# A change to a kernel

A Trainium2 kernel in Tile. Each change is traced through the code before it is run; then its result is given, and at the end why.

## The kernel

This version passes the check below. Lines that stand in the diff are not repeated here, as marked.

~~~python
from contextlib import ExitStack
import concourse.bass as bass
import concourse.tile as tile
from concourse import mybir
from concourse.bass import ts
from concourse.masks import make_identity
from concourse._compat import with_exitstack
F32 = mybir.dt.float32
BF16 = mybir.dt.bfloat16
I32 = mybir.dt.int32
I8 = mybir.dt.int8
AF = mybir.ActivationFunctionType
ALU = mybir.AluOpType
AX = mybir.AxisListType
PSUM = bass.MemoryType.PSUM
DRAM = bass.MemoryType.DRAM
P = 128
CLIP = 10.0
EPS = 1e-5
SLOPE = 0.2
FAR = -(2.0**127)
ABOVE, NONE = 64.0, -128.0
@with_exitstack
def tile_adj_attention__then__gat(
# ... lines 25 to 38 stand in the diff
    W: bass.AP,
    a: bass.AP,
    out: bass.AP,
):
    nc = tc.nc
    B, N, F = x.shape
    H, D = 4, 64
    CHUNK = 256
    KC = F // P
    NT = N // P
    IB = 512
# ... lines 50 to 62 stand in the diff
    nc.vector.tensor_copy(ident_h, ident)
    ones = const.tile([P, P], F32, name="ones")
# ... lines 65 to 220 stand in the diff
                            kT[h * D : (h + 1) * D, hp, ts(c, P)],
                            qT[h * D : (h + 1) * D, hp, :],
# ... lines 223 to 378 stand in the diff
        )
    args.append(nc.dram_tensor("out_0_dram", arrays["in_x_dram"].shape, F32, kind="ExternalOutput").ap())
    with tile.TileContext(nc) as tc:
        tile_adj_attention__then__gat(tc, *args)
    r = _run(nc, [arrays], core_ids=[0])
    return r.results[0]["out_0_dram"]
~~~

## The check

Each version is built for the chip and then run in the instruction-level simulator with its race detector on. The run must end, and the outputs must be finite and agree with the reference within bounds. A version can fail by a data race, a semaphore race, a deadlock, NaN or inf, wrong values, a read of memory that it has not written, or a refusal by the build. The simulator fills memory that was never written with NaN and refuses most reads of bytes that still belong to an earlier tile. Tile gives a tile its slot at its first write; tiles of one tag take their slots in the order in which the code first writes them, while other ready work may be reordered; a deadlock over slots is found when the kernel is built.

## Change 1, to the kernel above

~~~diff
--- before.py
+++ after.py
@@ -25,14 +25,16 @@
     ctx: ExitStack,
     tc: tile.TileContext,
     x: bass.AP,
+    xT: bass.AP,
     adj: bass.AP,
-    Wq: bass.AP,
+    adjT: bass.AP,
+    WqT: bass.AP,
     bq: bass.AP,
-    Wk: bass.AP,
+    WkT: bass.AP,
     bk: bass.AP,
-    Wv: bass.AP,
+    WvT: bass.AP,
     bv: bass.AP,
-    Wo: bass.AP,
+    WoT: bass.AP,
     bo: bass.AP,
     gamma: bass.AP,
     beta: bass.AP,
@@ -50,13 +52,22 @@
     NIB = N // IB
     TPB = IB // P
     NPAIR = H // 2
-    CPT = CHUNK // P
+    NCH = N // CHUNK
     DH = D // 2
+    HT = NT // 2
+    HN = N // 2
     QSCALE = 1.0 / D**0.5
     const = ctx.enter_context(tc.tile_pool(name="const", bufs=1))
     dram = ctx.enter_context(tc.tile_pool(name="dram", bufs=1, space=DRAM))
-    ps_2 = ctx.enter_context(tc.tile_pool(name="ps_2", bufs=3, space=PSUM))
+    dram3 = ctx.enter_context(tc.tile_pool(name="dram3", bufs=3, space=DRAM))
+    ps_s = ctx.enter_context(tc.tile_pool(name="ps_s", bufs=2, space=PSUM))
+    ps_u = ctx.enter_context(tc.tile_pool(name="ps_u", bufs=1, space=PSUM))
     ps_m = ctx.enter_context(tc.tile_pool(name="ps_m", bufs=2, space=PSUM))
+    one = ctx.enter_context(tc.tile_pool(name="one", bufs=1))
+    two = ctx.enter_context(tc.tile_pool(name="two", bufs=2))
+    three = ctx.enter_context(tc.tile_pool(name="three", bufs=3))
+    eight = ctx.enter_context(tc.tile_pool(name="eight", bufs=8))
+    ctx.enter_context(tc.manual_schedule())
     ident = const.tile([P, P], F32, name="ident")
     make_identity(nc, ident)
     ident_h = const.tile([P, P], BF16, name="ident_h")
@@ -65,156 +76,434 @@
     nc.vector.memset(ones, 1.0)
     nhalf = const.tile([P, TPB], F32, name="nhalf")
     nc.vector.memset(nhalf, -0.5)
+    shifts = const.tile([P, 3], F32, name="shifts")
+    nc.vector.memset(shifts[:, 0:1], -CLIP)
+    nc.vector.memset(shifts[:, 1:2], NONE)
+    nc.vector.memset(shifts[:, 2:3], -1.0)
+    def load_w(name, w):
+        t = const.tile([P, KC, F], F32, name=f"WT_{name}")
+        nc.sync.dma_start(out=t, in_=w.rearrange("(k p) o -> p k o", p=P))
+        return t
+    def load_c(name, v):
+        t = const.tile([P, KC], F32, name=name)
+        nc.sync.dma_start(out=t, in_=v.rearrange("(k p) -> p k", p=P))
+        return t
+    def xT_tile(b, ib, name):
+        t = three.tile([P, KC, IB], F32, tag="xT", name=f"xT_{name}{b}_{ib}")
+        nc.sync.dma_start(out=t, in_=xT[b, :, ts(ib, IB)].rearrange("(k p) n -> p k n", p=P))
+        return t
+    WT = {"k": load_w("k", WkT)}
+    first_xT = [xT_tile(0, ib, "k") for ib in range(2)]
+    WT["q"] = load_w("q", WqT)
+    bk_c = load_c("bk_c", bk)
+    bq_c = load_c("bq_c", bq)
+    nc.vector.tensor_scalar_mul(bq_c, bq_c, QSCALE)
+    mask = [dram.tile([NIB, 2, P, HT, IB], I8, name=f"mask{n}") for n in range(2)]
+    far = dram.tile([NT, 2, P, HN], BF16, name="far")
+    def mask_block(n, ib, hf, name):
+        t = two.tile([P, HT, IB], I8, tag=f"mask{n}", name=f"mk{n}_{name}")
+        nc.sync.dma_start(out=t, in_=mask[n][ib, hf])
+        return t
+    def raw_block(ib, hf, pieces):
+        raw = one.tile([P, HT, IB], I32, tag="wh", name=f"raw{ib}_{hf}")
+        w = HT // pieces
+        for i in range(pieces):
+            c0 = hf * HT + i * w
+            nc.sync.dma_start(
+                out=raw[:, ts(i, w), :],
+                in_=adjT[c0 * P : (c0 + w) * P, ts(ib, IB)].rearrange("(c p) q -> p c q", p=P),
+            )
+        return raw
+    def make_mask(n, m, raw, ib, hf, i, w):
+        r = slice(i, i + w)
+        nc.vector.tensor_scalar(m[:, r, :], raw[:, r, :], 0.0, None, (ALU.not_equal, ALU.is_gt)[n])
+        if n == 1:
+            for c in range(i, i + w):
+                t = hf * HT + c - ib * TPB
+                if 0 <= t < TPB:
+                    nc.vector.tensor_max(m[:, c, ts(t, P)], m[:, c, ts(t, P)], ident_h)
+        lo, hi = ((-CLIP, CLIP), (NONE, ABOVE))[n]
+        nc.scalar.activation(m[:, r, :], m[:, r, :], AF.Identity, bias=shifts[:, n : n + 1], scale=hi - lo)
+    def masks_made():
+        raw, m0 = first_raw, first_m0
+        for ib in range(NIB):
+            for hf in range(2):
+                if (ib, hf) != (0, 0):
+                    raw = raw_block(ib, hf, 1)
+                    m0 = two.tile([P, HT, IB], I8, tag="mask0", name=f"mk0_0_{ib}_{hf}")
+                    blocks0[ib, hf] = m0
+                    yield
+                    for i in range(0, HT, 4):
+                        make_mask(0, m0, raw, ib, hf, i, 4)
+                        yield
+                nc.sync.dma_start(out=mask[0][ib, hf], in_=m0)
+                m1 = two.tile([P, HT, IB], I8, tag="mask1", name=f"mb1_{ib}_{hf}")
+                for i in range(0, HT, 4):
+                    make_mask(1, m1, raw, ib, hf, i, 4)
+                    yield
+                nc.sync.dma_start(out=mask[1][ib, hf], in_=m1)
+    def far_made():
+        for it in range(NT):
+            raw = one.tile([P, N], I32, tag="sj_row", name=f"rawf{it}")
+            nc.sync.dma_start(out=raw, in_=adj[ts(it, P), :])
+            yield
+            yield
+            for hf in range(2):
+                fb = two.tile([P, HN], BF16, tag="fb", name=f"mf{it}_{hf}")
+                nc.vector.tensor_scalar(fb, raw[:, ts(hf, HN)], 0.0, None, ALU.is_gt)
+                t = it - hf * HT
+                if 0 <= t < HT:
+                    nc.vector.tensor_max(fb[:, ts(t, P)], fb[:, ts(t, P)], ident_h)
+                nc.vector.tensor_scalar(fb, fb, -1.0, -FAR, ALU.add, ALU.mult)
+                nc.sync.dma_start(out=far[it, hf], in_=fb)
+                yield
+    first_raw = raw_block(0, 0, 4)
+    first_xT.append(xT_tile(0, 2, "k"))
+    WT["v"] = load_w("v", WvT)
+    WT["o"] = load_w("o", WoT)
+    bv_c = load_c("bv_c", bv)
     def row_bc(name, v):
         t = const.tile([P, F], F32, name=name)
         nc.sync.dma_start(out=t, in_=v.partition_broadcast(P))
         return t
-    bv_bc = row_bc("bv_bc", bv)
     bo_bc = row_bc("bo_bc", bo)
     gamma_bc = row_bc("gamma_bc", gamma)
     beta_bc = row_bc("beta_bc", beta)
-    bk_c = const.tile([P, KC], F32, name="bk_c")
-    nc.sync.dma_start(out=bk_c, in_=bk.rearrange("(k p) -> p k", p=P))
-    bq_c = const.tile([P, KC], F32, name="bq_c")
-    nc.sync.dma_start(out=bq_c, in_=bq.rearrange("(k p) -> p k", p=P))
-    nc.vector.tensor_scalar_mul(bq_c, bq_c, QSCALE)
-    mask0 = const.tile([P, NT, N], I8, name="mask0")
-    mask1 = const.tile([P, NT, N], I8, name="mask1")
-    far = dram.tile([NT, P, N], BF16, name="far")
-    WT = {}
     W_aug = const.tile([P, KC, F + 2], F32, name="W_aug")
-    a_rep = {}
-    with tc.tile_pool(name="setup", bufs=2) as setup:
-        for name, w in (("q", Wq), ("k", Wk), ("v", Wv), ("o", Wo)):
-            wn = setup.tile([P, KC, F], F32, tag="wn", name=f"wn_{name}")
-            if name == "o":
-                by_half = w.rearrange("(o p) (h k m) -> p o k h m", p=P, h=H, k=2)
-                for o in range(KC):
-                    for k in range(2):
-                        nc.sync.dma_start(
-                            out=wn[:, o, ts(k, P)].rearrange("p (h m) -> p h m", h=H), in_=by_half[:, o, k]
+    nc.sync.dma_start(out=W_aug[:, :, 0:F], in_=W.rearrange("(k p) o -> p k o", p=P))
+    a_bc = []
+    for n in range(2):
+        t = one.tile([P, F], F32, tag=("hx", "ex")[n], name=f"a_bc{n}")
+        nc.sync.dma_start(out=t, in_=a[n * F : (n + 1) * F, :].rearrange("f o -> (f o)").partition_broadcast(P))
+        a_bc.append(t)
+    def weights_made():
+        for n in range(2):
+            for k in range(KC):
+                wa = one.tile([P, F], F32, tag="hr", name=f"wa{n}_{k}")
+                nc.vector.tensor_mul(wa, W_aug[:, k, 0:F], a_bc[n])
+                nc.vector.reduce_sum(W_aug[:, k, F + n : F + n + 1], wa, axis=AX.X)
+            yield
+        pb = ps_m.tile([P, F], F32, tag="m", name="pb")
+        for k in range(KC):
+            rep = one.tile([P, P], F32, tag="hr", name=f"bvr{k}")
+            nc.vector.tensor_scalar(rep, ones, bv_c[:, k : k + 1], None, ALU.mult)
+            nc.tensor.matmul(pb, rep, WT["o"][:, k, :], start=(k == 0), stop=(k == KC - 1))
+        nc.vector.scalar_tensor_tensor(bo_bc, pb, float(NCH), bo_bc, ALU.mult, ALU.add)
+    def proj_T(dst, name, xt, bias, scale, tag):
+        for o in range(NPAIR):
+            pm = ps_m.tile([P, IB], F32, tag="m", name=f"p{tag}_{o}")
+            for k in range(KC):
+                nc.tensor.matmul(pm, WT[name][:, k, ts(o, P)], xt[:, k, :], start=(k == 0), stop=(k == KC - 1))
+            nc.scalar.activation(dst[:, o, :], pm, AF.Identity, bias=bias[:, o : o + 1], scale=scale)
+    def make_kT(b, tiles):
+        kT = one.tile([P, NPAIR, N], F32, tag="kT", name=f"kT{b}")
+        for ib in range(NIB):
+            proj_T(kT[:, :, ts(ib, IB)], "k", tiles[ib], bk_c, 1.0, f"k{b}_{ib}")
+            if len(tiles) < NIB:
+                tiles.append(xT_tile(b, len(tiles), "k"))
+        return kT
+    def make_v(b, tiles):
+        v = one.tile([P, NT, F], F32, tag="v", name=f"v{b}")
+        for ib in range(NIB):
+            for t2 in range(TPB // 2):
+                pv = ps_m.tile([P, 2, F], F32, tag="m", name=f"pv{b}_{ib}_{t2}")
+                for j in range(2):
+                    for k in range(KC):
+                        nc.tensor.matmul(
+                            pv[:, j, :],
+                            tiles[ib][:, k, ts(2 * t2 + j, P)],
+                            WT["v"][:, k, :],
+                            start=(k == 0),
+                            stop=(k == KC - 1),
                         )
-            else:
-                nc.sync.dma_start(out=wn, in_=w.rearrange("(o p) i -> p o i", p=P))
-            pt = ps_m.tile([P, KC, F], F32, tag="m", name=f"pw_{name}")
-            for k in range(KC):
-                for o in range(KC):
-                    nc.tensor.transpose(pt[:, k, ts(o, P)], wn[:, o, ts(k, P)], ident)
-            WT[name] = const.tile([P, KC, F], F32, name=f"WT_{name}")
-            nc.vector.tensor_copy(WT[name], pt)
-        nc.sync.dma_start(out=W_aug[:, :, 0:F], in_=W.rearrange("(k p) o -> p k o", p=P))
-        for n in range(2):
-            a_bc = setup.tile([P, F], F32, tag="a_bc", name=f"a_bc{n}")
-            nc.sync.dma_start(
-                out=a_bc, in_=a[n * F : (n + 1) * F, :].rearrange("f o -> (f o)").partition_broadcast(P)
-            )
-            for k in range(KC):
-                wa = setup.tile([P, F], F32, tag="wa", name=f"wa{n}_{k}")
-                nc.vector.tensor_mul(wa, W_aug[:, k, 0:F], a_bc)
-                nc.vector.reduce_sum(W_aug[:, k, F + n : F + n + 1], wa, axis=AX.X)
-        for name, n, s in (("i", 0, 1.0), ("i2", 0, SLOPE), ("j", 1, 1.0)):
-            a_rep[name] = const.tile([P, KC, P], F32, name=f"a_rep_{name}")
-            for k in range(KC):
-                nc.vector.tensor_scalar(
-                    a_rep[name][:, k, :], ones, W_aug[:, k, F + n : F + n + 1], s, ALU.mult, ALU.mult
-                )
-        for it in range(NT):
-            araw = setup.tile([P, N], I32, tag="araw", name=f"araw{it}")
-            nc.sync.dma_start(out=araw, in_=adj[ts(it, P), :])
-            e0 = setup.tile([P, N], BF16, tag="e0", name=f"e0_{it}")
-            nc.vector.tensor_scalar(e0, araw, 0.0, None, ALU.not_equal)
-            e1 = setup.tile([P, N], BF16, tag="e1", name=f"e1_{it}")
-            nc.vector.tensor_scalar(e1, araw, 0.0, None, ALU.is_gt)
-            nc.vector.tensor_max(e1[:, ts(it, P)], e1[:, ts(it, P)], ident_h)
-            fb = setup.tile([P, N], BF16, tag="fb", name=f"fb{it}")
-            nc.vector.tensor_scalar(fb, e1, -1.0, -FAR, ALU.add, ALU.mult)
-            nc.sync.dma_start(out=far[it], in_=fb)
-            for g in range(2):
-                half = NT // 2
-                for e, m, hi, lo in ((e0, mask0, CLIP, -CLIP), (e1, mask1, ABOVE, NONE)):
-                    pt = ps_m.tile([P, half, P], BF16, tag="m", name=f"pm{it}_{g}")
-                    for c in range(half):
-                        nc.tensor.transpose(pt[:, c, :], e[:, ts(g * half + c, P)], ident_h)
-                    to = m[:, ts(g, half), ts(it, P)]
-                    nc.vector.tensor_scalar(to, pt, hi - lo, lo, ALU.mult, ALU.add)
-    big = ctx.enter_context(tc.tile_pool(name="big", bufs=1))
-    xp = ctx.enter_context(tc.tile_pool(name="xp", bufs=5))
-    wp = ctx.enter_context(tc.tile_pool(name="wp", bufs=2))
-    rp = ctx.enter_context(tc.tile_pool(name="rp", bufs=1))
-    ep = ctx.enter_context(tc.tile_pool(name="ep", bufs=4))
-    sp = ctx.enter_context(tc.tile_pool(name="sp", bufs=3))
+                nc.scalar.copy(v[:, ib * TPB + 2 * t2 : ib * TPB + 2 * t2 + 2, :], pv)
+            if len(tiles) < NIB:
+                tiles.append(xT_tile(b, len(tiles), "v"))
+        return v
+    def make_qT(b, ib, xt):
+        qT = one.tile([P, NPAIR, IB], F32, tag="qT", name=f"qT{b}_{ib}")
+        proj_T(qT, "q", xt, bq_c, QSCALE, f"q{b}_{ib}")
+        return qT
     def stats(src, name):
-        st = sp.tile([P, TPB, 6], F32, tag="st", name=f"st_{name}")
-        mv = sp.tile([P, TPB, 2], F32, tag="mv", name=f"mv_{name}")
+        st = two.tile([P, TPB, 6], F32, tag="st", name=f"st_{name}")
+        mv = two.tile([P, TPB, 2], F32, tag="mv", name=f"mv_{name}")
         for t in range(TPB):
             nc.vector.bn_stats(st[:, t, :], src[:, t, :])
             nc.vector.bn_aggr(mv[:, t, :], st[:, t, :])
-        rstd = sp.tile([P, TPB], F32, tag="rstd", name=f"rstd_{name}")
+        rstd = two.tile([P, TPB], F32, tag="rstd", name=f"rstd_{name}")
         nc.vector.tensor_scalar_add(rstd, mv[:, :, 1], EPS)
         nc.gpsimd.tensor_tensor(rstd, rstd, nhalf, ALU.pow)
         return mv, rstd
-    def normalize(dst, src, name):
-        mv, rstd = stats(src, name)
+    def normalize(dst, mv, rstd):
         for t in range(TPB):
             nc.vector.tensor_scalar(
-                dst[:, t, :], src[:, t, :], mv[:, t, 0:1], rstd[:, t : t + 1], ALU.subtract, ALU.mult
+                dst[:, t, :], dst[:, t, :], mv[:, t, 0:1], rstd[:, t : t + 1], ALU.subtract, ALU.mult
             )
-    def transposed(xs, name):
-        xT = big.tile([P, KC, N], F32, tag="xT", name=name)
-        for ib in range(NIB):
-            for k in range(KC):
-                pt = ps_m.tile([P, TPB, P], F32, tag="m", name=f"p_{name}_{ib}_{k}")
-                for t in range(TPB):
-                    nc.tensor.transpose(pt[:, t, :], xs[ib][:, t, ts(k, P)], ident)
-                nc.scalar.copy(xT[:, k, ts(ib, IB)], pt.rearrange("p t c -> p (t c)"))
-        return xT
     def bc_rows(v):
         return v.unsqueeze(1).to_broadcast([P, TPB, F])
-    for b in range(B):
-        xs = []
-        for ib in range(NIB):
-            xt = xp.tile([P, TPB, F], F32, tag="x", name=f"x{b}_{ib}")
-            nc.sync.dma_start(out=xt, in_=x[b, ts(ib, IB), :].rearrange("(t p) f -> p t f", p=P))
-            xs.append(xt)
-        xT = transposed(xs, f"xT{b}")
-        kT = big.tile([P, NPAIR, N], F32, tag="kT", name=f"kT{b}")
-        for ib in range(NIB):
-            for o in range(NPAIR):
-                pk = ps_m.tile([P, IB], F32, tag="m", name=f"pk{b}_{ib}_{o}")
-                for k in range(KC):
-                    nc.tensor.matmul(
-                        pk, WT["k"][:, k, ts(o, P)], xT[:, k, ts(ib, IB)], start=(k == 0), stop=(k == KC - 1)
-                    )
-                nc.scalar.activation(kT[:, o, ts(ib, IB)], pk, AF.Identity, bias=bk_c[:, o : o + 1])
-        v = big.tile([P, NT, F + 1], F32, tag="v", name=f"v{b}")
-        for c2 in range(NT // 2):
-            pv = ps_m.tile([P, 2, F], F32, tag="m", name=f"pv{b}_{c2}")
+    h_d = dram.tile([B, NIB, P, TPB, F], F32, name="h_d")
+    hT_d = dram.tile([B, NIB, P, KC, IB], F32, name="hT_d")
+    fin_done = [0] * B
+    fins = []
+    def fin(b, ib, ctxT):
+        xt = one.tile([P, TPB, F], F32, tag="x", name=f"x{b}_{ib}")
+        nc.sync.dma_start(out=xt, in_=x[b, ts(ib, IB), :].rearrange("(t p) f -> p t f", p=P))
+        yield
+        y = one.tile([P, TPB, F], F32, tag="y", name=f"y{b}_{ib}")
+        nc.gpsimd.tensor_add(y, xt, bc_rows(bo_bc))
+        nc.gpsimd.tensor_add(xt, xt, bc_rows(beta_bc))
+        for t2 in range(TPB // 2):
+            po = ps_m.tile([P, 2, F], F32, tag="m", name=f"po{b}_{ib}_{t2}")
             for j in range(2):
                 for k in range(KC):
                     nc.tensor.matmul(
-                        pv[:, j, :],
-                        xT[:, k, ts(2 * c2 + j, P)],
-                        WT["v"][:, k, :],
+                        po[:, j, :],
+                        ctxT[:, k, ts(2 * t2 + j, P)],
+                        WT["o"][:, k, :],
                         start=(k == 0),
                         stop=(k == KC - 1),
                     )
-            nc.vector.tensor_add(
-                v[:, ts(c2, 2), 0:F], pv, bv_bc.unsqueeze(1).to_broadcast([P, 2, F])
+            nc.vector.tensor_add(y[:, ts(t2, 2), :], po, y[:, ts(t2, 2), :])
+        mv, rstd = stats(y, f"a{b}_{ib}")
+        yield
+        normalize(y, mv, rstd)
+        nc.gpsimd.tensor_mul(y, y, bc_rows(gamma_bc))
+        nc.gpsimd.tensor_add(y, y, xt)
+        yield
+        mv, rstd = stats(y, f"b{b}_{ib}")
+        yield
+        normalize(y, mv, rstd)
+        nc.sync.dma_start(out=h_d[b, ib], in_=y)
+        yield
+        hT = three.tile([P, KC, IB], F32, tag="xT", name=f"hT{b}_{ib}")
+        for k in range(KC):
+            pt = ps_m.tile([P, TPB, P], F32, tag="m", name=f"pt{b}_{ib}_{k}")
+            for t in range(TPB):
+                nc.tensor.transpose(pt[:, t, :], y[:, t, ts(k, P)], ident)
+            nc.scalar.copy(hT[:, k, :], pt.rearrange("p t c -> p (t c)"))
+        nc.sync.dma_start(out=hT_d[b, ib], in_=hT)
+        fin_done[b] += 1
+    def maxima(b, ib, st):
+        mx = two.tile([P, TPB], F32, tag="mx", name=f"mx{b}_{ib}")
+        m2 = two.tile([P, 2, TPB], F32, tag="m2", name=f"m2{b}_{ib}")
+        fbs = []
+        def fb_load(n):
+            t, hf = n // 2, n % 2
+            fb = two.tile([P, HN], BF16, tag="fb", name=f"fb{b}_{ib}_{n}")
+            nc.sync.dma_start(out=fb, in_=far[ib * TPB + t, hf])
+            fbs.append(fb)
+        fb_load(0)
+        fb_load(1)
+        yield
+        yield
+        for t in range(TPB):
+            for hf in range(2):
+                fb = fbs[2 * t + hf]
+                nc.vector.tensor_tensor_reduce(
+                    out=fb,
+                    in0=st["sj_row"][:, ts(hf, HN)],
+                    in1=fb,
+                    scale=1.0,
+                    scalar=2 * FAR * 0.999,
+                    op0=ALU.add,
+                    op1=ALU.max,
+                    accum_out=m2[:, hf, t : t + 1],
+                )
+                if 2 * t + hf + 2 < 2 * TPB:
+                    fb_load(2 * t + hf + 2)
+            yield
+        s_i = st["sij"][:, ts(ib, TPB), 0]
+        nc.vector.tensor_max(mx, m2[:, 0, :], m2[:, 1, :])
+        nc.vector.tensor_add(mx, mx, s_i)
+        nc.vector.scalar_tensor_tensor(mx, mx, SLOPE, mx, ALU.mult, ALU.max)
+        nc.vector.tensor_sub(m2[:, 0, :], s_i, mx)
+        nc.vector.scalar_tensor_tensor(m2[:, 1, :], s_i, SLOPE, mx, ALU.mult, ALU.subtract)
+        pt = ps_m.tile([2 * TPB, P], F32, tag="m", name=f"pab{b}_{ib}")
+        nc.tensor.transpose(pt, m2.rearrange("p n t -> p (n t)"), ident)
+        rows = two.tile([2 * TPB, P], F32, tag="rows", name=f"abr{b}_{ib}")
+        nc.scalar.copy(rows, pt)
+        ab_d = dram3.tile([2 * TPB, P], F32, tag="ab_d", name=f"ab_d{b}_{ib}")
+        nc.sync.dma_start(out=ab_d, in_=rows)
+        yield
+        ab = two.tile([P, 2, IB], F32, tag="ab", name=f"ab{b}_{ib}")
+        nc.sync.dma_start(
+            out=ab.rearrange("p n q -> p (n q)"),
+            in_=ab_d.rearrange("r c -> (r c)").partition_broadcast(P),
+        )
+        st["ab"][ib] = ab
+        yield
+        yield
+    def fin1(b, ib, hx, acc):
+        hr = one.tile([P, TPB, F], F32, tag="hr", name=f"hr{b}_{ib}")
+        nc.sync.dma_start(out=hr, in_=h_d[b, ib])
+        yield
+        pr = ps_m.tile([P, TPB], F32, tag="m", name=f"pr{b}_{ib}")
+        for t in range(TPB):
+            nc.tensor.matmul(pr[:, t : t + 1], acc[:, ts(t, P)], ones[:, 0:1], start=True, stop=True)
+        r = two.tile([P, TPB], F32, tag="r1", name=f"r1{b}_{ib}")
+        nc.vector.reciprocal(r, pr)
+        for t in range(TPB):
+            nc.vector.tensor_scalar(hx[:, t, :], hx[:, t, :], r[:, t : t + 1], 1.0, ALU.mult, ALU.add)
+        ex = one.tile([P, TPB, F], F32, tag="ex", name=f"ex{b}_{ib}")
+        nc.scalar.activation(ex, hx, AF.Exp, bias=shifts[:, 2:3])
+        yield
+        nc.vector.scalar_tensor_tensor(hx, ex, 1.0, hx, ALU.min, ALU.max)
+        nc.gpsimd.tensor_add(hx, hx, hr)
+        yield
+        mv, rstd = stats(hx, f"c{b}_{ib}")
+        yield
+        normalize(hx, mv, rstd)
+        nc.sync.dma_start(out=out[b, ts(ib, IB), :].rearrange("(t p) f -> p t f", p=P), in_=hx)
+    def product(us, w, wh, c):
+        for t in range(TPB):
+            nc.tensor.matmul(
+                us[:, t, :], w[:, ts(t, P)], wh[:, c, :], start=(c == 0 and t % 2 == 0), stop=(c == NT - 1)
             )
-        for ib in range(NIB):
-            qT = wp.tile([P, NPAIR, IB], F32, tag="q", name=f"qT{b}_{ib}")
-            for o in range(NPAIR):
-                pq = ps_m.tile([P, IB], F32, tag="m", name=f"pq{b}_{ib}_{o}")
-                for k in range(KC):
-                    nc.tensor.matmul(
-                        pq, WT["q"][:, k, ts(o, P)], xT[:, k, ts(ib, IB)], start=(k == 0), stop=(k == KC - 1)
-                    )
-                nc.scalar.activation(qT[:, o, :], pq, AF.Identity, bias=bq_c[:, o : o + 1], scale=QSCALE)
-            ctxT = wp.tile([P, 2, IB], F32, tag="ctx", name=f"ctxT{b}_{ib}")
-            def scores(c):
-                es = []
+    def layer1():
+        late = None
+        for b in range(B):
+            while fin_done[b] < NIB or late:
+                if late:
+                    late()
+                    late = None
+                yield "beat"
+            hts = {}
+            def ht_load(ib):
+                t = three.tile([P, KC, IB], F32, tag="xT", name=f"hTl{b}_{ib}")
+                nc.sync.dma_start(out=t, in_=hT_d[b, ib])
+                hts[ib] = t
+            ht_load(0)
+            yield "beat"
+            wh = one.tile([P, NT, F], F32, tag="wh", name=f"wh{b}")
+            sij = two.tile([P, NT, 2], F32, tag="sij", name=f"sij{b}")
+            for ib in range(NIB):
+                if ib + 1 < NIB:
+                    ht_load(ib + 1)
+                for t in range(TPB):
+                    pw = ps_m.tile([P, F + 2], F32, tag="m", name=f"pw{b}_{ib}_{t}")
+                    for k in range(KC):
+                        nc.tensor.matmul(
+                            pw, hts[ib][:, k, ts(t, P)], W_aug[:, k, :], start=(k == 0), stop=(k == KC - 1)
+                        )
+                    nc.scalar.copy(wh[:, ib * TPB + t, :], pw[:, 0:F])
+                    nc.scalar.copy(sij[:, ib * TPB + t, :], pw[:, F : F + 2])
+                yield "beat"
+            sj = two.tile([P, 2, NT], F32, tag="sj", name=f"sj{b}")
+            nc.vector.tensor_copy(sj[:, 0, :], sij[:, :, 1])
+            nc.vector.tensor_scalar_mul(sj[:, 1, :], sij[:, :, 1], SLOPE)
+            pt = ps_m.tile([NT, P], F32, tag="m", name=f"psj{b}")
+            nc.tensor.transpose(pt, sj[:, 0, :], ident)
+            rows = two.tile([NT, P], F32, tag="rows", name=f"sjr{b}")
+            nc.scalar.copy(rows, pt)
+            sj_d = dram3.tile([NT, P], F32, tag="sj_d", name=f"sj_d{b}")
+            nc.sync.dma_start(out=sj_d, in_=rows)
+            sj_row = one.tile([P, N], F32, tag="sj_row", name=f"sj_row{b}")
+            nc.sync.dma_start(out=sj_row, in_=sj_d.rearrange("r c -> (r c)").partition_broadcast(P))
+            st = {"sij": sij, "sj_row": sj_row, "ab": {}}
+            for _ in maxima(b, 0, st):
+                yield "beat"
+            for ib in range(NIB):
+                nxt = maxima(b, ib + 1, st) if ib + 1 < NIB else iter(())
+                ab = st["ab"][ib]
+                mk = mask_block(1, ib, 0, f"{b}_{ib}_0")
+                mks = [mk, None]
+                us = None
+                acc = None
+                ws = {}
+                for c in range(NT):
+                    if c == 1:
+                        mks[1] = mask_block(1, ib, 1, f"{b}_{ib}_1")
+                    z = two.tile([P, IB], F32, tag="z", name=f"z{b}_{ib}_{c}")
+                    nc.scalar.activation(z, ab[:, 1, :], AF.Identity, bias=sj[:, 1, c : c + 1])
+                    nc.vector.scalar_tensor_tensor(z, ab[:, 0, :], sj[:, 0, c : c + 1], z, ALU.add, ALU.max)
+                    nc.vector.tensor_tensor(z, z, mks[c // HT][:, c % HT, :], ALU.min)
+                    w = three.tile([P, IB], F32, tag="w", name=f"w{b}_{ib}_{c}")
+                    nc.scalar.activation(w, z, AF.Exp)
+                    ws[c] = w
+                    if c == 1:
+                        acc = two.tile([P, IB], F32, tag="acc", name=f"acc{b}_{ib}")
+                        nc.gpsimd.tensor_add(acc, ws[0], ws[1])
+                    elif c:
+                        nc.gpsimd.tensor_add(acc, acc, w)
+                    if late:
+                        late()
+                        late = None
+                    if c:
+                        if c == 1:
+                            us = ps_u.tile([P, TPB, F], F32, tag="us", name=f"us{b}_{ib}")
+                        product(us, ws.pop(c - 1), wh, c - 1)
+                    if c >= 2:
+                        next(nxt, None)
+                    yield "step"
+                for _ in nxt:
+                    yield "beat"
+                def late(b=b, ib=ib, us=us, acc=acc, w=ws.pop(NT - 1), wh=wh):
+                    product(us, w, wh, NT - 1)
+                    hx = one.tile([P, TPB, F], F32, tag="hx", name=f"hx{b}_{ib}")
+                    nc.scalar.copy(hx, us)
+                    fins.append(fin1(b, ib, hx, acc))
+        if late:
+            late()
+    l1 = layer1()
+    l1_live = True
+    agenda = {}
+    beat = 0
+    credit = 0.0
+    RATE = 1.25
+    def at(when, fn):
+        agenda.setdefault(when, []).append(fn)
+    def side(steps):
+        nonlocal l1_live, credit
+        credit = min(credit + steps, 2.0)
+        while l1_live:
+            what = next(l1, None)
+            if what is None:
+                l1_live = False
+            elif what == "step":
+                credit -= 1.0
+                if credit >= 1.0:
+                    continue
+            break
+        for fn in agenda.pop(beat, []):
+            fn()
+        for g in list(fins):
+            if next(g, g) is g:
+                fins.remove(g)
+    first_m0 = two.tile([P, HT, IB], I8, tag="mask0", name="mk0_0_0_0")
+    blocks0 = {(0, 0): first_m0}
+    kT = make_kT(0, first_xT)
+    for i in range(0, HT, 2):
+        make_mask(0, first_m0, first_raw, 0, 0, i, 2)
+    qT = make_qT(0, 0, xT_tile(0, 0, "q"))
+    fins.append(weights_made())
+    fins.append(masks_made())
+    fins.append(far_made())
+    prev = None
+    v = None
+    total = B * NIB * NCH
+    mk0 = {}
+    for J in range(total + 1):
+        b, ib, j = J // (NIB * NCH), J // NCH % NIB, J % NCH
+        live = J < total
+        if live and j == 0:
+            ctxT = one.tile([P, 2, IB], F32, tag="ctx", name=f"ctxT{b}_{ib}")
+        cur = {"b": b, "ib": ib, "j": j, "es": [], "ctxT": ctxT, "v": None, "name": f"{b}_{ib}_{j}"}
+        for half in range(2):
+            c = 2 * j + half
+            if live:
+                if c % HT == 0:
+                    if b == 0:
+                        mk = blocks0[ib, c // HT]
+                    else:
+                        mk = mk0.pop((b, ib, c // HT))
+                if c % HT == 1:
+                    n = (b * NIB + ib) * 2 + c // HT + 1
+                    nb, nib, nhf = n // (2 * NIB), n // 2 % NIB, n % 2
+                    if 0 < nb < B:
+                        mk0[nb, nib, nhf] = mask_block(0, nib, nhf, f"{nb}_{nib}_{nhf}")
+                scs = []
                 for hp in range(NPAIR):
-                    sc = ps_2.tile([P, 2, IB], F32, tag="two", name=f"sc{b}_{ib}_{hp}_{c}")
+                    sc = ps_s.tile([P, 2, IB], F32, tag="sc", name=f"sc{b}_{ib}_{c}_{hp}")
                     for h in range(2):
                         nc.tensor.matmul(
                             sc[:, h, :],
@@ -223,156 +512,111 @@
                             start=True,
                             stop=True,
                         )
-                    cap = mask0[:, c, ts(ib, IB)].unsqueeze(1).to_broadcast([P, 2, IB])
-                    nc.vector.scalar_tensor_tensor(sc, sc, -CLIP, cap, ALU.max, ALU.min)
-                    e = ep.tile([P, 2, IB], F32, tag="e", name=f"e{b}_{ib}_{hp}_{c}")
-                    nc.scalar.activation(e, sc, AF.Exp)
-                    es.append(e)
-                return es
-            ud = {}
-            def values(c, es):
-                j, first, last = c // CPT, c % CPT == 0, c % CPT == CPT - 1
-                if first:
-                    ud["u"] = ps_2.tile([P, 2, IB], F32, tag="two", name=f"u{b}_{ib}_{j}")
-                    ud["d"] = ps_m.tile([P, IB], F32, tag="m", name=f"d{b}_{ib}_{j}")
-                u, d = ud["u"], ud["d"]
-                for part in range(3):
-                    for h in range(H):
-                        rows = slice(h * DH, (h + 1) * DH)
-                        f0 = h * D + part * DH
-                        nc.tensor.matmul(
-                            u[rows, part, :] if part < 2 else d[rows, :],
-                            v[:, c, f0 : f0 + DH] if part < 2 else ones[:, 0:DH],
-                            es[h // 2][:, h % 2, :],
-                            start=first,
-                            stop=last,
+                    scs.append(sc)
+                cap = mk[:, c % HT, :].unsqueeze(1).to_broadcast([P, 2, IB])
+                for hp in range(NPAIR):
+                    nc.vector.scalar_tensor_tensor(scs[hp], scs[hp], -CLIP, cap, ALU.max, ALU.min)
+                for hp in range(NPAIR):
+                    e = eight.tile([P, 2, IB], F32, tag="e", name=f"e{b}_{ib}_{c}_{hp}")
+                    nc.scalar.activation(e, scs[hp], AF.Exp)
+                    cur["es"].append(e)
+            if prev is not None:
+                if half == 0:
+                    prev["un"] = three.tile([P, 2, IB], F32, tag="un", name=f"un{prev['name']}")
+                for part in ((0,), (1, 2))[half]:
+                    m = ps_m.tile([P, IB], F32, tag="m", name=f"u{prev['name']}_{part}")
+                    for i in range(2):
+                        pc = 2 * prev["j"] + i
+                        for h in range(H):
+                            f0 = h * D + part * DH
+                            nc.tensor.matmul(
+                                m[h * DH : (h + 1) * DH, :],
+                                prev["v"][:, pc, f0 : f0 + DH] if part < 2 else ones[:, 0:DH],
+                                prev["es"][2 * i + h // 2][:, h % 2, :],
+                                start=(i == 0),
+                                stop=(i == 1),
+                            )
+                    if part < 2:
+                        nc.scalar.copy(prev["un"][:, part, :], m)
+                    else:
+                        ds = two.tile([P, IB], F32, tag="ds", name=f"ds{prev['name']}")
+                        nc.scalar.copy(ds, m)
+                        dc = two.tile([P, IB // DH], F32, tag="dc", name=f"dc{prev['name']}")
+                        nc.sync.dma_start(
+                            out=dc, in_=ds.rearrange("(h m) (n w) -> h m n w", m=DH, n=DH)[:, 0, :, :]
                         )
-                if last:
-                    r = rp.tile([P, IB], F32, tag="r", name=f"r{b}_{ib}_{j}")
-                    nc.vector.reciprocal(r, d)
-                    r2 = r.unsqueeze(1).to_broadcast([P, 2, IB])
-                    if j == 0:
-                        nc.vector.tensor_mul(ctxT, u, r2)
-                    else:
-                        un = wp.tile([P, 2, IB], F32, tag="un", name=f"un{b}_{ib}_{j}")
-                        nc.vector.tensor_mul(un, u, r2)
-                        nc.gpsimd.tensor_add(ctxT, ctxT, un)
-            pending = []
-            for c in range(NT):
-                pending.append((c, scores(c)))
-                if len(pending) > 1:
-                    values(*pending.pop(0))
-            for args in pending:
-                values(*args)
-            y = wp.tile([P, TPB, F], F32, tag="y", name=f"y{b}_{ib}")
-            for t2 in range(TPB // 2):
-                po = ps_m.tile([P, 2, F], F32, tag="m", name=f"po{b}_{ib}_{t2}")
-                for j in range(2):
-                    for k in range(KC):
-                        nc.tensor.matmul(
-                            po[:, j, :],
-                            ctxT[:, k, ts(2 * t2 + j, P)],
-                            WT["o"][:, k, :],
-                            start=(k == 0),
-                            stop=(k == KC - 1),
-                        )
-                nc.vector.tensor_add(y[:, ts(t2, 2), :], po, xs[ib][:, ts(t2, 2), :])
-            nc.gpsimd.tensor_add(y, y, bc_rows(bo_bc))
-            normalize(y, y, f"a{b}_{ib}")
-            nc.gpsimd.tensor_mul(y, y, bc_rows(gamma_bc))
-            nc.gpsimd.tensor_add(y, y, bc_rows(beta_bc))
-            nc.gpsimd.tensor_add(y, y, xs[ib])
-            normalize(xs[ib], y, f"b{b}_{ib}")
-        xT = transposed(xs, f"hT{b}")
-        wh = big.tile([P, NT, F + 1], F32, tag="v", name=f"wh{b}")
-        nc.vector.memset(wh[:, :, F : F + 1], 1.0)
-        sij = sp.tile([P, NT, 2], F32, tag="sij", name=f"sij{b}")
-        for t in range(NT):
-            pw = ps_m.tile([P, F + 2], F32, tag="m", name=f"pwh{b}_{t}")
-            for k in range(KC):
-                nc.tensor.matmul(pw, xT[:, k, ts(t, P)], W_aug[:, k, :], start=(k == 0), stop=(k == KC - 1))
-            nc.vector.tensor_copy(sij[:, t, :], pw[:, F : F + 2])
-            nc.vector.tensor_copy(wh[:, t, 0:F], pw[:, 0:F])
-        sj2 = sp.tile([P, NT], F32, tag="sj2", name=f"sj2{b}")
-        nc.vector.tensor_scalar_mul(sj2, sij[:, :, 1], SLOPE)
-        sj_row = big.tile([P, N], F32, tag="kT", name=f"sj_row{b}")
-        for ib in range(NIB):
-            pj = ps_m.tile([P, IB], F32, tag="m", name=f"pj{b}_{ib}")
-            for k in range(KC):
-                nc.tensor.matmul(
-                    pj, a_rep["j"][:, k, :], xT[:, k, ts(ib, IB)], start=(k == 0), stop=(k == KC - 1)
-                )
-            nc.scalar.copy(sj_row[:, ts(ib, IB)], pj)
-        for ib in range(NIB):
-            mx = sp.tile([P, TPB], F32, tag="mx", name=f"mx{b}_{ib}")
-            for t in range(TPB):
-                fb = wp.tile([P, N], BF16, tag="ctx", name=f"fb{b}_{ib}_{t}")
-                nc.sync.dma_start(out=fb, in_=far[ib * TPB + t])
-                nc.vector.tensor_tensor_reduce(
-                    out=fb,
-                    in0=sj_row,
-                    in1=fb,
-                    scale=1.0,
-                    scalar=2 * FAR * 0.999,
-                    op0=ALU.add,
-                    op1=ALU.max,
-                    accum_out=mx[:, t : t + 1],
-                )
-            nc.vector.tensor_add(mx, mx, sij[:, ts(ib, TPB), 0])
-            nc.vector.scalar_tensor_tensor(mx, mx, SLOPE, mx, ALU.mult, ALU.max)
-            dg = wp.tile([P, TPB, P], F32, tag="un", name=f"dg{b}_{ib}")
-            for t in range(TPB):
-                nc.vector.tensor_scalar(dg[:, t, :], ident, mx[:, t : t + 1], -1.0, ALU.mult, ALU.mult)
-            ab = wp.tile([P, 2, IB], F32, tag="q", name=f"ab{b}_{ib}")
-            for n, name in enumerate(("i", "i2")):
-                pa = ps_m.tile([P, IB], F32, tag="m", name=f"pa{b}_{ib}_{n}")
-                for k in range(KC):
-                    nc.tensor.matmul(
-                        pa, a_rep[name][:, k, :], xT[:, k, ts(ib, IB)], start=(k == 0), stop=False
-                    )
-                nc.tensor.matmul(pa, ones, dg.rearrange("p t c -> p (t c)"), start=False, stop=True)
-                nc.scalar.copy(ab[:, n, :], pa)
-            us = [ps_2.tile([P, 2, IB], F32, tag="two", name=f"us{b}_{ib}_{n}") for n in range(TPB // 2)]
-            for c in range(NT):
-                e = ep.tile([P, 2, IB], F32, tag="e", name=f"g{b}_{ib}_{c}")
-                w, z = e[:, 0, :], e[:, 1, :]
-                nc.scalar.activation(z, ab[:, 1, :], AF.Identity, bias=sj2[:, c : c + 1])
-                nc.vector.scalar_tensor_tensor(z, ab[:, 0, :], sij[:, c, 1:2], z, ALU.add, ALU.max)
-                nc.vector.tensor_tensor(z, z, mask1[:, c, ts(ib, IB)], ALU.min)
-                nc.scalar.activation(w, z, AF.Exp)
-                for t in range(TPB):
-                    nc.tensor.matmul(
-                        us[t // 2][:, t % 2, 0 : F + 1],
-                        w[:, ts(t, P)],
-                        wh[:, c, :],
-                        start=(c == 0),
-                        stop=(c == NT - 1),
-                    )
-            hx = wp.tile([P, TPB, F], F32, tag="y", name=f"hx{b}_{ib}")
-            r = sp.tile([P, TPB], F32, tag="rd", name=f"rd{b}_{ib}")
-            ex = ep.tile([P, TPB, F], F32, tag="e", name=f"ex{b}_{ib}")
-            for t in range(TPB):
-                u = us[t // 2][:, t % 2, :]
-                nc.vector.reciprocal(r[:, t : t + 1], u[:, F : F + 1])
-                nc.vector.tensor_scalar(hx[:, t, :], u[:, 0:F], r[:, t : t + 1], None, ALU.mult)
-            nc.vector.tensor_scalar_min(ex, hx, 0.0)
-            nc.scalar.activation(ex, ex, AF.Exp)
-            nc.vector.scalar_tensor_tensor(hx, ex, -1.0, hx, ALU.add, ALU.max)
-            nc.gpsimd.tensor_add(hx, hx, xs[ib])
-            normalize(hx, hx, f"c{b}_{ib}")
-            nc.sync.dma_start(out=out[b, ts(ib, IB), :].rearrange("(t p) f -> p t f", p=P), in_=hx)
-_INS = [
-    "x", "adj", "L0_gnn_Wq", "L0_gnn_bq", "L0_gnn_Wk", "L0_gnn_bk", "L0_gnn_Wv", "L0_gnn_bv",
-    "L0_gnn_Wo", "L0_gnn_bo", "L0_gnn_gamma", "L0_gnn_beta", "L1_gnn_W", "L1_gnn_a",
-]
+                        prev["dc"] = dc
+                        def inverse(p=prev):
+                            nc.vector.reciprocal(p["dc"], p["dc"])
+                            p["rd"] = dram3.tile([H, IB], F32, tag="rd", name=f"rd{p['name']}")
+                            nc.sync.dma_start(out=p["rd"].rearrange("h (m w) -> (h m) w", m=DH), in_=p["dc"])
+                        def spread(p=prev):
+                            p["r"] = two.tile([P, IB], F32, tag="r", name=f"r{p['name']}")
+                            nc.sync.dma_start(out=p["r"], in_=p["rd"].unsqueeze(1).to_broadcast([H, DH, IB]))
+                        def scaled(p=prev):
+                            r2 = p["r"].unsqueeze(1).to_broadcast([P, 2, IB])
+                            if p["j"] == 0:
+                                nc.vector.tensor_mul(p["ctxT"], p["un"], r2)
+                            else:
+                                nc.vector.tensor_mul(p["un"], p["un"], r2)
+                                nc.gpsimd.tensor_add(p["ctxT"], p["ctxT"], p["un"])
+                            if p["j"] == NCH - 1:
+                                fins.append(fin(p["b"], p["ib"], p["ctxT"]))
+                        at(beat + 1, inverse)
+                        at(beat + 2, spread)
+                        at(beat + 3, scaled)
+            side(RATE)
+            if half == 1:
+                if live and j == NCH - 2 and J + 2 < total:
+                    nb, nib = (b, ib + 1) if ib + 1 < NIB else (b + 1, 0)
+                    xq = xT_tile(nb, nib, "q")
+                if live and j == NCH - 1 and J + 1 < total:
+                    if nb != b:
+                        tiles = [xT_tile(nb, i, "k") for i in range(2)]
+                    qT = make_qT(nb, nib, xq)
+                    if nb != b:
+                        kT = make_kT(nb, tiles)
+                        tiles_v = [xT_tile(nb, i, "v") for i in range(3)]
+                if live and J % (NIB * NCH) == 0:
+                    if b == 0:
+                        tiles_v = [xT_tile(0, i, "v") for i in range(3)]
+                    v = make_v(b, tiles_v)
+                if live:
+                    cur["v"] = v
+            beat += 1
+        prev = cur if live else None
+    while agenda or fins or l1_live:
+        side(3.0)
+        beat += 1
 def kernel(**inputs):
     import numpy as _np
     import concourse.bacc as _bacc
     from concourse.bass_utils import run_bass_kernel_spmd as _run
     nc = _bacc.Bacc("TRN2", target_bir_lowering=False, num_devices=1)
+    i = {k.replace("L0_gnn_", "").replace("L1_gnn_", ""): _np.asarray(v) for k, v in inputs.items()}
+    def halves(v):
+        return v.reshape(4, 2, 32, -1).transpose(1, 0, 2, 3).reshape(v.shape)
+    laid = {
+        "x": i["x"],
+        "xT": i["x"].transpose(0, 2, 1),
+        "adj": i["adj"],
+        "adjT": i["adj"].T,
+        "WqT": i["Wq"].T,
+        "bq": i["bq"],
+        "WkT": i["Wk"].T,
+        "bk": i["bk"],
+        "WvT": i["Wv"].T,
+        "bv": halves(i["bv"]),
+        "WoT": halves(i["Wo"].T),
+        "bo": i["bo"],
+        "gamma": i["gamma"],
+        "beta": i["beta"],
+        "W": i["W"],
+        "a": i["a"],
+    }
     arrays, args = {}, []
-    for name in _INS:
-        v = _np.ascontiguousarray(inputs[name])
+    for name, v in laid.items():
+        v = _np.ascontiguousarray(v)
         arrays[f"in_{name}_dram"] = v
         args.append(
             nc.dram_tensor(f"in_{name}_dram", v.shape, mybir.dt.from_np(v.dtype), kind="ExternalInput").ap()
~~~

### Trace

1. The diff, hunk by hunk.
   - Signature: `xT`, `adjT` and transposed weights replace on-chip transposes.
   - Pools: `ps_s`, `ps_u`, `ps_m` in PSUM; `one`, `two`, `three`, `eight` in SBUF; DRAM `dram3`; and `tc.manual_schedule()`.
   - Masks: go to DRAM (`mask`, `far`), built by generators `masks_made` and `far_made` through tags `wh`, `sj_row`, `mask0`, `mask1`, `fb`.
   - Attention: a flat loop over J with agenda and `side`; tags `e`, `un`, `ds`, `dc`, `r`, `ctx`, `kT`, `v`, `qT`, `xT`.
   - Layer 1: a generator with `late`; tags `us`, `w`, `z`, `acc`, `hx`, `ex`, `hr`, `ab`.
   - Host: `halves` permutes `bv` and `Wo`; the arrays follow the signature order.

2. Sizes. `H, D = 4, 64` gives F = 256 and KC = 2. The input sizes are not printed. `first_xT.append(xT_tile(0, 2, "k"))` needs NIB ≥ 3, and `raw_block(0, 0, 4)` needs HT divisible by 4. N = 2048 fits: NT 16, HT 8, NIB 4, NCH 8. N = 4096 would double `kT`, `v` and `wh` past the space.

3. PSUM: `sc` is two banks × 2, `us` two banks × 1, `m` one bank × 2. That is 8 of 8.

4. SBUF in bytes, small tiles rounded to 32.
   - const: 14784.
   - one: 3 × 16384 (`wh`, `kT`, `v`) + 8192 + 7 × 4096 = 86016.
   - two: masks 16384, `fb` 4096, `ab` 8192, `z`, `acc`, `ds`, `r` 16384, small ones 2176, total 47232.
   - three: 12288 + 6144 + 12288 = 30720.
   - eight: 32768.
   - The sum is 211520. The Trainium skill's SBUF page leaves about 208 KiB, which is 212992. It fits by about 1,300.

5. Arithmetic.
   - `WoT` and `bv` are permuted by halves, matching `u` rows h*32 with parts 0 and 1.
   - Each chunk is normalised separately, so bv enters NCH times; `float(NCH)` times bv·Wo is added into `bo_bc`.
   - `hx` carries +1: min(exp(h), 1) max (h+1) equals elu+1, and the last normalisation removes the constant.
   - Mask int8 values are ±10 and 64/-128, all in range. These close.

6. PSUM flags. Does `start=(c == 0 and t % 2 == 0)` lose t = 1? Columns t = 0 and 1 share a bank. The Trainium skill's PSUM page says a first matmul clears the bank's bits and a later flagless one overwrites where clear. So t = 1 overwrites at c = 0 and then accumulates. Closed.

7. Beat timing. `beat += 1` and `side(RATE)` sit inside `for half`, so a beat is 2J + half, and the scores of chunk c of batch 0 are at beat 16·ib + c.
   - `un` (3): written at 2J+2, last used in `scaled` four beats later; three live at the peak.
   - `e` (8): four current plus four previous. Fits.
   - `ctx` (1): last read in `fin` at beat 21, next first written by `scaled` at beat 22. Fits by one beat.
   - `v` and `kT`: replaced after their last readers are emitted.
   - `us`: `late` copies it out before the c == 1 tile.

8. `xT` (3). `fin` writes and stores `hT` inside one step, at beat 16m+9. At the first start of layer 1, `ht_load` runs at beats 74 to 77, and `xq` is loaded at 77, after that beat's `side`. With hts[3] and `xq` live there are two. At a batch border, `xq` plus two k tiles make three, and no layer-1 load is live there. Closed for the early batches; a drift of about two beats per batch does not reach the border soon.

9. `mask0` (2 slots). The scores read `cap = mk[:, c % HT, :]`, so block n of batch 0 is read at beats 8n to 8n+7. `masks_made` writes it. Step 0 at beat 0 does half of block 0's `m1`, step 1 the rest, and step 2 loads raw for block 1 and yields. Steps 3 and 4 run `make_mask(0, ...)`; 5 and 6 do `m1`. Each later block therefore takes five steps, and block n is first written at beat 5n−2.
   - Block 1: beat 3, second slot, free.
   - Block 2: beat 8, slot of block 0, last read at beat 7. Free.
   - Block 3: beat 13, slot of block 1, which is read until c = 15 at beat 15. Not free. Block 2 holds the other slot and is needed at beats 16 to 23.

10. Does anything slow the generator? `side` calls `next(g, g)` on every member of `fins` once per beat without testing for slots. `mk = blocks0[ib, c // HT]` holds block 1 through beats 8 to 15. So the `tensor_scalar` that first writes block 3 comes before the `scalar_tensor_tensor` instructions of chunks 14 and 15, both on VectorE. The write waits for block 1's release, and the release waits for VectorE instructions behind the write. The gap grows: block 4 is written at 18, while block 2 is read until 23.

11. Can VectorE go past the waiting write? With a reordering scheduler, chunk 14 is ready and would go first, and the cycle would vanish. But `ctx.enter_context(tc.manual_schedule())` covers the whole body, and the agenda spaces work by beats as though written order were engine order. The Trainium skill calls VectorE's queue strict FIFO. What `manual_schedule` exactly does is in no printed line; its name says the code's order stands.

12. Remaining places. `far_made` takes 64 beats and its `sj_row` tile ends before layer 1's, at about 79. The raw tiles in `wh` end by about beat 37, before `wh` at 75. `hx` and `ex` first serve `a_bc`, read in the first beats. `dc` and `r` use DMAs whose two sides have unlike shapes but equal counts (4·32·16 = 128·16); the builder's handling is not printed.

13. Weighing. Values, PSUM and space close, space narrowly. The one count that does not close is `mask0`: block 3 is written at beat 13 into a slot read until 15. Under written order this is a certain cycle on VectorE, found at build. Under reordering it would only be a delay. The forecast is a slot deadlock, with real doubt over `manual_schedule`.

Verdict before the run: it deadlocks (chance of passing: 36 in 100).

### Result

The version deadlocked.

~~~text
DeadlockException: Deadlock detected!
Tile mk0_0_1_1_721 (needed by I-761, InstTensorScalarPtr from kernel.py::119) is waiting for a slot of tag 'mask0' of pool 'two' (bufs=2); all of that tag's slots are held by mk0_0_0_1_338, mk0_0_1_0_530.
Tile sc0_0_15_0_800 (needed by I-801, InstMatmult from kernel.py::508) is waiting for a slot of tag 'sc' of pool 'ps_s' (bufs=2); all of that tag's slots are held by sc0_0_14_0_765, sc0_0_14_1_768.
If the tiles on a line above must be live at the same time, raise bufs= for their tag or give some of them another tag.
  line 625, in kernel: with tile.TileContext(nc) as tc:
~~~

## Trying a fix

Step 9 found it: `mk0_0_1_1_721` is block 3, first written at beat 13 by I-761, while `mk0_0_0_1_338` is read until beat 15 and `mk0_0_1_0_530` holds the other slot. Chunk 14's held `sc` tiles confirm step 11's VectorE cycle. Blocks need a period of HT beats, not five.

~~~diff
--- before.py
+++ after.py
@@ -133,5 +133,6 @@
                     m0 = two.tile([P, HT, IB], I8, tag="mask0", name=f"mk0_0_{ib}_{hf}")
                     blocks0[ib, hf] = m0
-                    yield
+                    for _ in range(HT - 2 * (HT // 4)):
+                        yield
                     for i in range(0, HT, 4):
                         make_mask(0, m0, raw, ib, hf, i, 4)
~~~

With the inferred HT of 8, four yields replace one and the period is eight. Block n is written at beats 8n-2 and 8n-1, after its slot's last read at 8n-9 and before its use at 8n. The last raw tile ends at beat 57, before batch 1's first `mask0` load and well before `wh` near 75. No space is added. The risk is a later slot conflict or a value fault that the build stop hid. Chance of passing: 77 in 100.

The patched version stopped with an error in the simulator.

~~~text
RuntimeError: I-4677: start=False matmul into us0_0_4045 outside an open accumulation group in that PSUM bank (none started, already stopped, or the data belongs to another group): missing start=True?
~~~

### A second try, on top of the first

The slot deadlock is gone; the run now reaches a fault that it hid. I-4677 is a matmul with `start=False` into `us0_0_4045`, in a bank with no open group. Each bank of `us` holds two t columns and one group, opened at c = 0 by even t. The change's `stop=(c == NT - 1)` also stops at even t, so odd t finds the group already stopped. Over six hundred numbers separate the tile from I-4677, which fits the last product, run by `late`, rather than c = 0. Step 6 checked only the start. The stop can come from the bank's last matmul, odd t at c = NT - 1. Adding a start at odd t would instead clear the even column's bits. `pv` and `po` complete one column's group before opening the next.

~~~diff
--- before.py
+++ after.py
@@ -359,5 +359,9 @@
         for t in range(TPB):
             nc.tensor.matmul(
-                us[:, t, :], w[:, ts(t, P)], wh[:, c, :], start=(c == 0 and t % 2 == 0), stop=(c == NT - 1)
+                us[:, t, :],
+                w[:, ts(t, P)],
+                wh[:, c, :],
+                start=(c == 0 and t % 2 == 0),
+                stop=(c == NT - 1 and t % 2 == 1),
             )
     def layer1():
~~~

Each bank now has one start, at c = 0 with even t, and one stop, at c = 15 with odd t, so every matmul between them meets an open group. The copy to `hx` follows both stops. No tile or byte is added. What remains is layer 1's tail, `fin1`, and most of the later batches, which the simulator has not yet run; a value fault or a race there could still show. Chance of passing: 82 in 100.

The patched version passed the check.

The pass confirms the new pace and the moved `stop`; the patched version was not run on a chip. The first patch cures the slot fault and gives up mask-building lead; the extra yields could also follow `mask[1]`'s store. The second changes only a flag. "Blocks need a period of HT beats" is too strict: seven also fits these blocks. "before batch 1's first `mask0` load" is false: at beat 57 that load precedes `side`.

## Why change 1 failed

First fault: a first write waits until a slot of its tag is free, which is the message's rule. The order on the Vector engine is the code's, evidently kept under `manual_schedule()`. Before the change `mask0` and `mask1` were whole tiles in `const`, so no mask slot was ever reused.

Second fault: in the simulator these `start=False` matmuls need an open accumulation group in their PSUM bank, and here, where each matmul into `us` writes all 128 partitions, a stop closes the group for the whole bank. Columns t = 0 and 1 of `us` share a bank, so the stop belongs on that bank's last matmul. The old kernel gave each t a bank of its own with its own start and stop.

The Trainium skill's PSUM page reports that the last-matmul flag has no observable effect on trn2. There the sums would come out the same with either placement, so the second patch mends no fault that a chip would meet and only quiets the check.

On a chip. The build stops while the instructions are being ordered, so no program exists and nothing reaches a chip.

The trace in hindsight. Steps 9 and 10 decided the first run: the 5n−2 rule recounts correctly. Step 6 closed too early. Its account of the start flag and of the written-bits holds, but it did not look at `stop=(c == NT - 1)`, at which the simulator stopped once the slots were mended. Step 13 carried the gap on: its claim that PSUM closes, with `mask0` as the one count that does not, is false for the simulator's group rule. Step 11 rested on a guess about `manual_schedule`, whose definition is not printed; the result fits written order being kept. The patched version keeps the change's pools and tags, and its pass settles that they build. Block 4 at beat 18, the later cycle of step 10, was never reached.

To carry over. When a generator advanced once per beat fills a tag whose readers move at another pace, compare the beat of each first write with the last reads of the tiles that then hold the tag's slots, beyond the first couple of blocks, in the engine's written order. Where the matmuls of several columns interleave in one PSUM bank, check the stop as well as the start: the first matmul of the shared group starts it and the last one stops it.
